# A change to a kernel

A Trainium2 kernel in raw Bass. Each change is traced through the code before it is run; then its result is given, and at the end why.

## The kernel

This version passes the check below. Parts that the changes do not touch are left out, as marked.

~~~python
from contextlib import ExitStack
import numpy as np
import concourse.bass as bass
from concourse import mybir
F32 = mybir.dt.float32
BF16 = mybir.dt.bfloat16
U32 = mybir.dt.uint32
ALU = mybir.AluOpType
ACT = mybir.ActivationFunctionType
AX = mybir.AxisListType.X
P = 128
BATCH, SEQ = 2, 1024
TOKENS = BATCH * SEQ
NT = TOKENS // P
TPB = SEQ // P
BANK = 512
# ... lines 17 to 34 left out
    def sb(self, name, shape, dt=F32):
        return self.ctx.enter_context(self.nc.sbuf_tensor(f"{self.name}_{name}", shape, dt))
    def ps(self, name, banks, dt=F32):
        return self.ctx.enter_context(self.nc.psum_tensor(f"{self.name}_{name}", [P, banks, BANK], dt))
    def sem(self, name):
        self.sems.append(self.ctx.enter_context(self.nc.semaphore(f"{self.name}_{name}")))
        return self.sems[-1]
# ... lines 42 to 45 left out
        self.eng, self.sem, self.n = eng, sem, 0
    def step(self, ins):
        ins.then_inc(self.sem, 1)
        self.n += 1
        self.eng.wait_ge(self.sem, self.n)
# ... lines 51 to 55 left out
        block = ph.block()
        @block.sync
        def _(sp):
            sp.dma_start(m.X[:], dram["x"].rearrange("b (t p) d -> p (b t) d", p=P)).then_inc(loaded, 16)
            sp.wait_ge(loaded, 16)
        @block.vector
        def _(dve):
            chain = Chain(dve, made)
            nc.vector.memset(m.ones[:], 1.0)
            nc.vector.memset(m.neghalf[:], -0.5)
            chain.step(nc.vector.memset(m.blockdiag[:], 0.0))
            for h in range(2):
                nc.vector.memset(m.blockdiag[64 * h:64 * h + 64, 64 * h:64 * h + 64], 1.0)
# ... lines 69 to 90 left out
def norm_phase(nc, m, name, add, norm, out=None):
# ... lines 92 to 98 left out
        stat_done, aggr_done, var_done, rstd_done, shift_done, norm_done, own_done = (
            [ph.sem(f"{s}{k}") for k in range(2)] for s in ("stat", "aggr", "var", "rstd", "shift", "norm", "own"))
        x_added = ph.sem("x_added")
        turn_done = ph.sem("turn_done")
        turn_kept = ph.sem("turn_kept")
        block = ph.block()
# ... lines 105 to 163 left out
        def _(pool):
            for k, q in ORDER:
                pool.wait_ge(var_done[k], q + 1)
                nc.gpsimd.tensor_tensor(rstd[:, k, 4 * q:4 * q + 4], rstd[:, k, 4 * q:4 * q + 4], m.neghalf[:, 0:4],
                                        ALU.pow).then_inc(rstd_done[k], 1)
# ... lines 169 to 184 left out
        def _(pe):
            if norm:
                for t in range(NT):
                    wait_normalised(pe, 1, t)
                    nc.tensor.transpose(turned[:, t // 4, t % 4 * P:(t % 4 + 1) * P], m.XN[:, t, :],
                                        m.ident[:]).then_inc(turn_done, 1)
        @block.sync
        def _(sp):
            if out is not None:
                rows = out.rearrange("b (t p) d -> p (b t) d", p=P)
                for half in range(2):
                    tiles = slice(half * TPB, (half + 1) * TPB)
                    sp.wait_ge(x_added, (half + 1) * TPB)
                    sp.dma_start(rows[:, tiles, :], m.X[:, tiles, :]).then_inc(m.stored, 16)
                sp.wait_ge(m.stored, 32)
class Memory:
    def __init__(self, nc, ctx):
        def sb(name, shape, dt=F32):
            return ctx.enter_context(nc.sbuf_tensor(name, shape, dt))
        self.X = sb("X", [P, NT, P])
        self.XN = sb("XN", [P, NT, P])
        self.Y = sb("Y", [P, NT, P])
        self.HT = sb("HT", [P, TOKENS])
        self.ident = sb("ident", [P, P])
# ... lines 209 to 219 left out
        self.wsem = [ctx.enter_context(nc.semaphore(f"weights_loaded_{i}")) for i in range(8)]
# ... lines 221 to 239 left out
    views, at = {}, s % 2 * WPART[0]
    for name, rows, n in PACKS[s]:
# ... lines 242 to 246 left out
        at = s % 2 * WPART[0]
# ... lines 248 to 266 left out
        select = ph.sb("select", [48, 16, 64], BF16)
# ... lines 268 to 277 left out
        block = ph.block()
        UNITS = [(t, half) for t in range(TPB) for half in range(2)]
        @block.sync
        def _(sp):
            load_weights(sp, m, dram, s + 1)
# ... lines 283 to 350 left out
                def spread(u):
                    half, c = u // 8, u % 8
                    if c == 0:
                        pe.wait_ge(S["zt_kept"], 2 * b + half + 1)
                    if u >= 2:
                        pe.wait_ge(S["qz_done"], 16 * b + u - 1)
                    nc.tensor.matmul(proj[:, 2 + u % 2, :], select[:, 2 * c:2 * c + 2, :].rearrange("p h d -> p (h d)"),
                                     zT[:, half, :], start=True, stop=True).then_inc(S["spread_done"], 1)
# ... lines 359 to 522 left out
def small_head_attention(nc, m, dram, s, router):
    w = weight_views(m, s)
    with ExitStack() as keep:
        def kept(name, shape, dt):
            return keep.enter_context(nc.sbuf_tensor(name, shape, dt))
# ... lines 528 to 530 left out
        with Phase(nc, "hprep") as ph:
# ... lines 532 to 535 left out
            bias = ph.sb("bias", [P, 384])
            proj = ph.ps("proj", 2)
            turned = ph.ctx.enter_context(nc.psum_tensor("hprep_turned", [P, 2, 1024], BF16))
# ... lines 539 to 543 left out
            def _(sp):
                load_weights(sp, m, dram, s + 1)
# ... lines 546 to 645 left out
            outT = ph.sb("outT", [P, BANK])
# ... lines 647 to 814 left out
class Router:
    def __init__(self, nc, ctx):
        def sb(name, shape, dt=F32):
            return ctx.enter_context(nc.sbuf_tensor(f"router_{name}", shape, dt))
# ... lines 819 to 840 left out
def top2_experts(nc, m, dram, s, router):
    w = weight_views(m, s)
    E = 8
# ... lines 844 to 848 left out
        select = ph.sb("select", [24, E, P], BF16)
        scaled = ph.sb("scaled", [P, 3, BANK])
        spread = ph.ps("spread", 2)
# ... lines 852 to 854 left out
        gt_done, gt_kept, pt_done, pt_kept, sel_done, spread_done, scaled_done, used, y_done = (
            ph.sem(x) for x in ("gt_done", "gt_kept", "pt_done", "pt_kept", "sel_done", "spread_done", "scaled_done",
                                "used", "y_done"))
        block = ph.block()
        @block.gpsimd
        def _(pool):
            nc.gpsimd.memset(select[:], 0.0).then_inc(sel_done, 1)
            for r in range(3):
                pool.wait_ge(sel_done, r + 1)
                nc.gpsimd.affine_select(out=select[:], in_=select[:], compare_op=ALU.not_equal, fill=1.0, base=-8 * r,
                                        pattern=[[-1, E], [0, P]], channel_multiplier=1).then_inc(sel_done, 1)
# ... lines 866 to 906 left out
        def _(act):
            for c in range(4):
                act.wait_ge(gt_done, 4 * (c + 1))
                nc.scalar.activation(gT[:, c * BANK:(c + 1) * BANK], turned[0:8, c % 2, :], ACT.Copy).then_inc(gt_kept, 1)
            for half in range(2):
                act.wait_ge(pt_done, half + 1)
                nc.scalar.activation(partsT[:, half * 1024:(half + 1) * 1024], turnedb[0:24, 0, :],
                                     ACT.Copy).then_inc(pt_kept, 1)
# ... lines 915 to 931 left out
        last = nc.vector.max(out=top[:, g, :], in_=gates[:, g, :])
    chain.step(last)
    for g in range(NT):
        last = nc.vector.max_index(where[:, g, :], top[:, g, :], gates[:, g, :])
# ... lines 936 to 946 left out
def causal_attention(nc, m, dram, s, name, groups, heads, scale, out_proj):
    w = weight_views(m, s)
    D = P // heads
    GROUPS = [(b, c) for b in range(BATCH) for c in range(groups)]
# ... lines 951 to 965 left out
        for part in range(6):
# ... lines 967 to 983 left out
    EVENTS = schedule()
# ... lines 985 to 987 left out
    with Phase(nc, name) as ph:
# ... lines 989 to 1001 left out
        misc_done, misc_kept, s_done, negmax_done, exp_done, t_done, t_kept, pv_done, chain_sem = (
            ph.sem(x) for x in ("misc_done", "misc_kept", "s_done", "negmax_done", "exp_done", "t_done", "t_kept",
                                "pv_done", "chain"))
        block = ph.block()
# ... lines 1006 to 1008 left out
        def _(sp):
            load_weights(sp, m, dram, s + 1)
# ... lines 1011 to 1101 left out
        def _(dve):
            chain = Chain(dve, chain_sem)
            for what, idx, k in EVENTS:
# ... lines 1105 to 1123 left out
                elif what == "values":
# ... lines 1125 to 1130 left out
                    else:
                        to = m.Y[:, GROUPS[g][0] * TPB + i, :]
# ... lines 1133 to 1144 left out
def swiglu_experts(nc, m, dram, s):
    w = weight_views(m, s)
    E, IC = 8, 4
    UNITS = [(tc, e, ic) for tc in range(NT // 4) for e in range(E) for ic in range(IC)]
    with Phase(nc, "swiglu") as ph:
# ... lines 1150 to 1157 left out
        silu = ph.sb("silu", [P, 2, BANK])
# ... lines 1159 to 1162 left out
        (router_done, chain_sem, exp_in, exp_out, gu_done, silu_done, hid_done, down_done, y_done) = (
            ph.sem(x) for x in ("router_done", "chain", "exp_in", "exp_out", "gu_done", "silu_done", "hid_done",
                                "down_done", "y_done"))
        block = ph.block()
        @block.sync
        def _(sp):
            load_weights(sp, m, dram, s + 1)
# ... lines 1170 to 1173 left out
                last = nc.tensor.matmul(router[:, 0, 8 * g:8 * g + 8], m.HT[:, g * P:(g + 1) * P], w["gate"], start=True,
                                        stop=True)
# ... lines 1176 to 1198 left out
        def _(act):
            act.wait_ge(exp_in, 1)
            nc.scalar.activation(gates[:], gates[:], ACT.Exp).then_inc(exp_out, 1)
            for n in range(len(UNITS)):
                act.wait_ge(gu_done, 2 * n + 1)
                if n >= 2:
                    act.wait_ge(hid_done, n - 1)
                nc.scalar.activation(silu[:, n % 2, :], gate_up[:, 2 * (n % 2), :], ACT.Silu).then_inc(silu_done, 1)
# ... lines 1207 to 1245 left out
HID = 341
# ... lines 1247 to 1249 left out
def shift_tokens(nc, m, name, Z, ZS):
    with Phase(nc, name) as ph:
        moved, kept, first = ph.sem("moved"), ph.sem("kept"), ph.sem("first")
        block = ph.block()
        @block.vector
        def _(dve):
            nc.vector.tensor_copy(ZS[:, :, 0:WIN], Z[:, :, 0:WIN]).then_inc(kept, 1)
        @block.gpsimd
        def _(pool):
            for b in range(BATCH):
                nc.gpsimd.memset(ZS[0:1, b * TPB, WIN:P], 0.0).then_inc(first, 1)
        @block.sync
        def _(sp):
            sp.dma_start(ZS[1:P, :, WIN:P], Z[0:P - 1, :, WIN:P]).then_inc(moved, 16)
            for b in range(BATCH):
                t = b * TPB
                sp.dma_start(ZS[0:1, t + 1:t + TPB, WIN:P], Z[P - 1:P, t:t + TPB - 1, WIN:P]).then_inc(moved, 16)
            sp.wait_ge(moved, 16 * (1 + BATCH))
def rotary_scale_phase(nc, m, w, l, tables, scaled):
    with Phase(nc, f"tables{l}") as ph:
        rows = ph.ps("rows", 1)
        spread = ph.sb("spread", [P, 2, 64])
        rows_done, spread_done = ph.sem("rows_done"), ph.sem("spread_done")
        done = ph.sem("done")
        block = ph.block()
        @block.tensor
        def _(pe):
            for k, name in enumerate(("qscale", "kscale")):
                last = nc.tensor.matmul(rows[:, 0, 64 * k:64 * k + 64], m.ones[0:1, :], w[name][:, 64 * l:64 * l + 64],
                                        start=True, stop=True)
            last.then_inc(rows_done, 1)
# ... lines 1281 to 1311 left out
        block = ph.block()
# ... lines 1313 to 1420 left out
        def _(pool):
            for i in range(TPB):
                pool.wait_ge(clamp_done, i + 1)
                nc.gpsimd.tensor_tensor(rnorm[:, i % 2, :], rnorm[:, i % 2, :], m.neghalf[:], ALU.pow).then_inc(rnorm_done, 1)
                pool.wait_ge(cs_done, 3 * i + 3)
                if i >= 3:
                    pool.wait_ge(t_done, 2 * (i - 3) + 1)
                nc.gpsimd.tensor_tensor(rotated[:, i % 3, 0, :], cospart[:, i % 2, 0, :], sinpart[:, i % 2, 0, :],
                                        ALU.add).then_inc(addq_done, 1)
def local_attention(nc, m, w, l, b, Z, qT, kT, v, qnorm, band_first):
    with Phase(nc, f"local{l}{b}") as ph:
# ... lines 1432 to 1442 left out
        (s_done, chain_sem, negmax_done, exp_done, t_done, t_kept, pv_done, o_done, ot_done, ot_kept, y_done, z_done) = (
            ph.sem(x) for x in ("s_done", "chain", "negmax_done", "exp_done", "t_done", "t_kept", "pv_done", "o_done",
                                "ot_done", "ot_kept", "y_done", "z_done"))
        block = ph.block()
# ... lines 1447 to 1452 left out
        def _(pe):
# ... lines 1454 to 1475 left out
            def values(n):
# ... lines 1477 to 1480 left out
                for hh, (c, j) in enumerate(HEADS):
                    h = 2 * (2 * q4 + c) + j
                    to = outp[:, 0, 64 * h:64 * h + 64]
# ... lines 1484 to 1512 left out
        def _(act):
            def keep(n):
                if n >= 2:
                    act.wait_ge(pv_done, n - 1)
                for pair in range(2):
                    e = 2 * n + pair
                    act.wait_ge(t_done, e + 1)
                    to, src = probsT[:, n % 2, 2 * pair:2 * pair + 2, :], turned[:, e % 2, :].rearrange("p (k q) -> p k q", k=2)
                    nc.scalar.activation(to[:, :, 0:P], src[:, :, 0:P], ACT.Copy)
                    nc.scalar.activation(to[0:WIN, :, P:2 * P], src[0:WIN, :, P:2 * P], ACT.Copy).then_inc(t_kept, 1)
            for n in range(N + 2):
                if n >= 2:
                    keep(n - 2)
                if n < N:
# ... lines 1527 to 1532 left out
                    for hh, (c, j) in enumerate(HEADS):
                        h = 2 * (2 * q4 + c) + j
                        nc.scalar.activation(probs[:, n % 3, hh, :], score_at(n, c, j), ACT.Exp,
                                             bias=negmax[:, n % 3, hh:hh + 1], scale=qnorm[:, i, h:h + 1],
# ... lines 1537 to 1580 left out
def gated_mlp(nc, m, w, l, Z, ZS, into):
    with Phase(nc, f"mlp{l}") as ph:
# ... lines 1583 to 1595 left out
        block = ph.block()
# ... lines 1597 to 1600 left out
        ROWS = [P, P, HID - 2 * P]
# ... lines 1602 to 1640 left out
        def _(pool):
            for q in range(NT // 4):
                pool.wait_ge(var_done, q + 1)
                nc.gpsimd.tensor_tensor(rstd[:, 4 * q:4 * q + 4], rstd[:, 4 * q:4 * q + 4], m.neghalf[:, 0:4],
                                        ALU.pow).then_inc(rstd_done, 1)
        @block.scalar
        def _(act):
# ... lines 1648 to 1652 left out
            for n, (tc, c) in enumerate(UNITS):
# ... lines 1654 to 1657 left out
                nc.scalar.activation(gelu[0:r, n % 2, :], agp[0:r, 2 * (n % 2) + 1, :], ACT.Gelu,
                                     bias=b1[0:r, 3 + c:4 + c]).then_inc(gelu_done, 1)
        @block.tensor
        def _(pe):
# ... lines 1662 to 1668 left out
            def project(tc):
# ... lines 1670 to 1672 left out
                for j in range(4):
                    to = down[:, tc % 2, j * P:(j + 1) * P]
# ... lines 1675 to 1693 left out
def local_transformer(nc, m, dram, s):
    w = weight_views(m, s)
    with ExitStack() as keep:
        def kept(name, shape):
            return keep.enter_context(nc.sbuf_tensor(f"loc_{name}", shape, F32))
        ZS = kept("ZS", [P, NT, P])
        scaled = kept("scaled", [P, 4, TPB, 64])
        qT = kept("qT", [P, 4, SEQ])
        kT = kept("kT", [P, 4, WIN + SEQ])
        v = kept("v", [P, TPB + 1, BANK])
        qnorm = kept("qnorm", [P, TPB, 8])
        band_first = kept("band_first", [P, SPAN])
        Z = m.XN
        with Phase(nc, "locfirst") as ph:
            copied = ph.sem("copied")
            block = ph.block()
            @block.sync
            def _(sp):
                sp.wait_ge(m.wsem[s], 16)
                load_weights(sp, m, dram, s + 1)
            @block.gpsimd
            def _(pool):
                nc.gpsimd.tensor_copy(band_first[:, WIN:SPAN], m.band[:, WIN:SPAN]).then_inc(copied, 1)
                nc.gpsimd.memset(band_first[:, 0:WIN], NEG).then_inc(copied, 1)
        tables = [w[k] for k in ("cosq", "sinq", "cosk", "sink")]
        for l in range(LAYERS):
            rotary_scale_phase(nc, m, w, l, tables, scaled)
            for b in range(BATCH):
                rotary_qkv(nc, m, w, l, b, Z, scaled, qT, kT, v, qnorm)
                local_attention(nc, m, w, l, b, Z, qT, kT, v, qnorm, band_first)
            shift_tokens(nc, m, f"shift{l}", Z, ZS)
# ... lines 1725 to 1731 stand in the diff
        mv = ph.sb("mv", [P, NT, 2])
# ... lines 1733 to 1741 stand in the diff
            sp.wait_ge(m.wsem[s], 16)
            load_weights(sp, m, dram, s + 1)
        @block.gpsimd
        def _(pool):
            for q in range(G):
# ... lines 1747 to 1752 stand in the diff
                if q < G:
                    for t in range(4 * q, 4 * q + 4):
                        nc.vector.bn_stats(stats[:, t, :], m.XN[:, t, :]).then_inc(stat_done, 1)
                    for t in range(4 * q, 4 * q + 4):
                        dve.wait_ge(stat_done, t + 1)
# ... lines 1758 to 1761 left out
                if q >= 1:
                    four = slice(4 * q - 4, 4 * q)
                    dve.wait_ge(rstd_done, q)
                    nc.vector.scalar_tensor_tensor(out=shift[:, four], in0=mv[:, four, 0], scalar=-1.0,
                                                   in1=rstd[:, four], op0=ALU.mult, op1=ALU.mult).then_inc(shift_done, 1)
                    dve.wait_ge(shift_done, q)
                    for t in (4 * q - 3, 4 * q - 1):
                        nc.vector.tensor_scalar(U[:, t, :], m.XN[:, t, :], rstd[:, t:t + 1], shift[:, t:t + 1], ALU.mult,
                                                ALU.add).then_inc(own_done, 1)
            dve.wait_ge(m.wsem[s], 16)
            for r in range(3):
                nc.vector.tensor_copy(Wx3[:, :, 2 * NS * r:2 * NS * (r + 1)],
                                      w["Wx"].rearrange("p (q n) -> p q n", n=RANK + 2 * NS)[:, :, RANK:RANK + 2 * NS]
                                      ).then_inc(x_done, 1)
            dve.wait_ge(a_done, 1)
            nc.vector.tensor_scalar(negA[:], negA[:], -1.0, None, ALU.mult).then_inc(neg_done, 1)
        @block.scalar
        def _(act):
            act.wait_ge(m.wsem[s], 16)
            nc.scalar.activation(negA[:], w["Alog"], ACT.Exp).then_inc(a_done, 1)
            for q in range(G):
                act.wait_ge(shift_done, q + 1)
# ... lines 1784 to 1798 stand in the diff
        rest = ph.sb("rest", [96, SEQ])
# ... lines 1800 to 1812 stand in the diff
        @block.tensor
        def _(pe):
            for half in range(2):
                for j in range(4):
                    i = 4 * half + j
                    t = b * TPB + (i if d == 0 else TPB - 1 - i)
                    to = dbl[:, half, j * P:(j + 1) * P]
                    if d == 0:
                        last = nc.tensor.transpose(to, U[:, t, :], m.ident[:])
# ... lines 1822 to 1835 stand in the diff
                    q = (NCH * d + ch) * (RANK + 2 * NS)
                    last = nc.tensor.matmul(dbl[0:RANK, 2 * half, :], w["Wx"][:, q:q + RANK], rhs[ch], start=(ch == 0),
                                            stop=(ch == NCH - 1))
                last.then_inc(dbl_done, 1)
                for ch in range(NCH):
# ... lines 1841 to 1847 stand in the diff
                                     dt[:, part(half)], start=True, stop=True).then_inc(dl_done, 1)
# ... lines 1849 to 1883 stand in the diff
            for ch in range(NCH):
                nc.scalar.activation(soft[:, 2 * ch:2 * ch + 2, :], soft[:, 2 * ch:2 * ch + 2, :], ACT.Ln,
                                     bias=1.0).then_inc(ln_done, 1)
        if (d, b) == (0, 0):
            @block.gpsimd
            def _(pool):
                nc.gpsimd.memset(select[:], 0.0).then_inc(sel_done, 1)
                for r in range(3):
                    pool.wait_ge(sel_done, r + 1)
                    nc.gpsimd.affine_select(out=select[:], in_=select[:], compare_op=ALU.not_equal, fill=1.0,
                                            base=-32 * r, pattern=[[-1, 2 * NS], [0, P]],
                                            channel_multiplier=1).then_inc(sel_done, 1)
        @block.vector
        def _(dve):
            chain = Chain(dve, chain_sem)
            nc.vector.memset(padded[:, :, 0:TAPS - 1], 0.0).then_inc(padded_clear, 1)
            for half in range(2):
# ... lines 1901 to 1917 stand in the diff
                at = part(half)
                chain.step(nc.vector.tensor_copy(bchi[:, at], src))
# ... lines 1920 to 1925 stand in the diff
                for k in range(NCH * half, NCH * half + NCH):
                    ch = DELTAS[k][0]
                    dve.wait_ge(dl_done, k + 1)
                    dve.wait_ge(abs_done, k + 1)
                    nc.vector.tensor_scalar(delta[:, ch, at], ring[:, 2 * ch + half, :], bdt[:, ch:ch + 1], 0.0,
                                            ALU.add, ALU.max).then_inc(relu_done, 1)
            dve.wait_ge(relu_done, 4)
            for ch in range(NCH):
                dve.wait_ge(ln_done, ch + 1)
# ... lines 1935 to 1992 stand in the diff
                                                stop=(ch == NCH - 1))
# ... lines 1994 to 2004 stand in the diff
                for half in range(2):
                    for j in range(4):
                        i = TPB - 1 - (4 * half + j)
                        last = nc.tensor.matmul(bspread[:, half, j * P:(j + 1) * P], back[:, i, :], m.flip[:],
                                                start=True, stop=True)
# ... lines 2010 to 2072 stand in the diff
                nc.vector.scalar_tensor_tensor(out=outT[:, d, at:at + BANK], in0=bspread[:, half, :],
                                               scalar=w["bout"][:, d:d + 1], in1=m.HT[:, at:at + BANK], op0=ALU.add,
                                               op1=ALU.add).then_inc(fin, 1)
def mamba_gate(nc, m, w, outT):
    with Phase(nc, "mgate") as ph:
        total = ph.sb("total", [P, 2, BANK])
        gate = ph.sb("gate", [P, 2, BANK])
        mixed = ph.sb("mixed", [P, 2, BANK])
        gv = ph.ps("gv", 4)
        turned = ph.ps("turned", 2)
        chain_sem, gv_done, gate_done, mixed_done, turn_done, y_done = (
            ph.sem(x) for x in ("chain", "gv_done", "gate_done", "mixed_done", "turn_done", "y_done"))
        block = ph.block()
        CH = NT // 4
        def keep(act, c):
            act.wait_ge(turn_done, c + 1)
            nc.scalar.activation(m.Y[:, 4 * c:4 * c + 4, :].rearrange("p t n -> p (t n)"), turned[:, c % 2, :],
                                 ACT.Copy).then_inc(y_done, 1)
        @block.tensor
        def _(pe):
            def turn(c):
                pe.wait_ge(mixed_done, c + 1)
                if c >= 2:
                    pe.wait_ge(y_done, c - 1)
# ... lines 2097 to 2112 left out
        def _(act):
            for c in range(CH):
# ... lines 2115 to 2117 left out
                nc.scalar.activation(gate[:, c % 2, :], gv[:, 2 * (c % 2), :], ACT.Sigmoid,
                                     bias=w["bg"][:, 0:1]).then_inc(gate_done, 1)
# ... lines 2120 to 2123 left out
        def _(dve):
            chain = Chain(dve, chain_sem)
            for c in range(CH):
                tot, mix = total[:, c % 2, :], mixed[:, c % 2, :]
                chain.step(nc.vector.tensor_tensor(tot, outT[:, 0, c * BANK:(c + 1) * BANK],
                                                   outT[:, 1, c * BANK:(c + 1) * BANK], ALU.add))
                dve.wait_ge(gv_done, 2 * c + 2)
                if c >= 2:
                    dve.wait_ge(turn_done, c - 1)
# ... lines 2133 to 2135 left out
                chain.step(nc.vector.tensor_tensor(mix, mix, gate[:, c % 2, :], ALU.mult))
                chain.step(nc.vector.tensor_tensor(mix, mix, tot, ALU.add))
                nc.vector.tensor_scalar(mix, mix, 0.5, None, ALU.mult).then_inc(mixed_done, 1)
def bidirectional_mamba(nc, m, dram, s):
    w = weight_views(m, s)
    with ExitStack() as keep:
        def kept(name, shape, dt=F32):
            return keep.enter_context(nc.sbuf_tensor(f"mamba_{name}", shape, dt))
        xc = kept("xc", [P, NCH, SEQ])
        sz = kept("sz", [P, NCH, SEQ])
        delta = kept("delta", [P, NCH, SEQ])
        du = kept("du", [P, NCH, SEQ])
        BC3 = kept("BC3", [96, SEQ], BF16)
        select = kept("select", [96, 2 * NS, P], BF16)
# ... lines 2150 to 2160 stand in the diff
    E, G, PERG, CH = 32, 8, 4, 16
    UNITS = [(tc, c) for tc in range(NT // 4) for c in range(CH + 1)]
    with Phase(nc, "grouped") as ph:
        scores = ph.sb("scores", [P, NT, E])
        biased = ph.sb("biased", [P, NT, E])
# ... lines 2166 to 2177 left out
        select = ph.sb("select", [96, CH, P], BF16)
        silu = ph.sb("silu", [P, 2, BANK])
        wide_ones = ph.sb("wide_ones", [1, BANK])
        gated = ph.sb("gated", [P, 2, BANK])
        hidden = ph.sb("hidden", [P, 3, BANK])
        gate_up = ph.ps("gate_up", 4)
        spread = ph.ps("spread", 2)
        down = ph.ps("down", 1)
        turned = ph.ctx.enter_context(nc.psum_tensor("grouped_turned", [P, 1, 1024], BF16))
# ... lines 2187 to 2191 left out
        block = ph.block()
# ... lines 2193 to 2206 left out
            nc.tensor.matmul(down[:, 0, 0:E], m.ones[0:1, :], w["bias"], start=True, stop=True).then_inc(bias_done, 1)
            for g in range(NT):
                last = nc.tensor.matmul(spread[:, 0, E * g:E * (g + 1)], m.HT[:, g * P:(g + 1) * P], w["gate"],
                                        start=True, stop=True)
# ... lines 2211 to 2343 left out
            def _(sp):
                load_weights(sp, m, dram, S0)
# ... lines 2346 to 2350 left out
    half = np.arange(0, 64, 2, dtype=np.float32)
# ... lines 2352 to 2366 left out
    at = 0
    for name, rows, n in PACKS[s]:
# ... lines 2369 to 2420 left out
def kernel(**inputs):
# ... lines 2422 to 2428 left out
    dram = {k: nc.dram_tensor(f"in_{k}_dram", a.shape, mybir.dt.from_np(a.dtype), kind="ExternalInput").ap()
# ... lines 2430 to 2435 left out
~~~

## The check

Each version is built for the chip and then run in the instruction-level simulator with its race detector on. The run must end, and the outputs must be finite and agree with the reference within bounds. A version can fail by a data race, a semaphore race, a deadlock, NaN or inf, wrong values, a read of memory that it has not written, or a refusal by the build. The simulator fills memory that was never written with NaN and refuses most reads of bytes that still belong to an earlier tile.

## Change 1, to the kernel above

~~~diff
--- before.py
+++ after.py
@@ -1725,7 +1725,7 @@
             gated_mlp(nc, m, w, l, Z, ZS, m.Y if l == 1 else Z)
 DI, NS, RANK, TAPS = 256, 16, 64, 4
 NCH = DI // P
-def mamba_setup(nc, m, dram, s, w, U, negA, Wx3):
+def mamba_setup(nc, m, dram, s, w, U, negA, Wx3, taps):
     G = NT // 4
     with Phase(nc, "msetup") as ph:
         stats = ph.sb("stats", [P, NT, 6])
@@ -1733,9 +1733,9 @@
         rstd = ph.sb("rstd", [P, NT])
         shift = ph.sb("shift", [P, NT])
         (a_done, neg_done, x_done, stat_done, aggr_done, var_done, rstd_done, shift_done, norm_done,
-         own_done) = (
+         own_done, taps_done) = (
             ph.sem(x) for x in ("a_done", "neg_done", "x_done", "stat_done", "aggr_done", "var_done",
-                                "rstd_done", "shift_done", "norm_done", "own_done"))
+                                "rstd_done", "shift_done", "norm_done", "own_done", "taps_done"))
         block = ph.block()
         @block.sync
         def _(sp):
@@ -1747,6 +1747,10 @@
                 pool.wait_ge(var_done, q + 1)
                 nc.gpsimd.tensor_tensor(rstd[:, 4 * q:4 * q + 4], rstd[:, 4 * q:4 * q + 4], m.neghalf[:, 0:4],
                                         ALU.pow).then_inc(rstd_done, 1)
+            pool.wait_ge(m.wsem[s], 16)
+            for q in range(2 * NCH * TAPS):
+                nc.gpsimd.tensor_tensor(taps[:, q, :], m.ident[:], w["convw"][:, q:q + 1].broadcast_to([P, P]),
+                                        ALU.mult).then_inc(taps_done, 1)
         @block.vector
         def _(dve):
             for q in range(G + 1):
@@ -1784,15 +1788,16 @@
                 for t in (4 * q, 4 * q + 2):
                     nc.scalar.activation(U[:, t, :], m.XN[:, t, :], ACT.Identity, bias=shift[:, t:t + 1],
                                          scale=rstd[:, t:t + 1]).then_inc(norm_done, 1)
-def mamba_front(nc, m, w, d, b, U, xc, sz, delta, du, BC3, Wx3, select):
+def mamba_front(nc, m, w, d, b, U, xc, sz, delta, du, BC3, Wx3, select, taps, rows, crows):
     INS = [(0, 0), (1, 0), (0, 1), (1, 1), (2, 0), (2, 1), (3, 0), (3, 1)]
     CONVS = DELTAS = [(0, 0), (1, 0), (0, 1), (1, 1)]
+    EVENTS = [("in", u) for u in range(6)] + [("conv", 0), ("conv", 1), ("in", 6), ("in", 7), ("conv", 2), ("conv", 3)]
+    kept_at = {e: k + 1 for k, e in enumerate(EVENTS)}
     def part(half):
         return slice(half * BANK, (half + 1) * BANK)
     with Phase(nc, f"front{d}{b}") as ph:
         UT = ph.sb("UT", [P, SEQ])
         padded = ph.sb("padded", [P, NCH, TAPS - 1 + SEQ])
-        conv = ph.sb("conv", [P, NCH, SEQ])
         dt = ph.sb("dt", [RANK, SEQ])
         bchi = ph.sb("bchi", [96, SEQ], BF16)
         bcmid = ph.sb("bcmid", [96, SEQ], BF16)
@@ -1800,13 +1805,18 @@
         soft = ph.sb("soft", [P, 4, BANK])
         ring = ph.ps("ring", 4)
         dbl = ph.ps("dbl", 4)
-        (turn_done, turn_kept, padded_clear, in_done, in_kept, conv_sem, conv_done, xc_done, dbl_done, dt_kept, dl_done,
-         relu_done, abs_done, exp_done, ln_done, delta_done, chain_sem) = (
-            ph.sem(x) for x in ("turn_done", "turn_kept", "padded_clear", "in_done", "in_kept", "conv_sem", "conv_done",
-                                "xc_done", "dbl_done", "dt_kept", "dl_done", "relu_done", "abs_done", "exp_done",
-                                "ln_done", "delta_done", "chain"))
-        sel_done = ph.sem("sel_done")
+        (turn_done, turn_kept, padded_clear, ring_done, ring_kept, dbl_done, dt_kept, rows_kept, dl_done,
+         relu_done, abs_done, exp_done, ln_done, chain_sem) = (
+            ph.sem(x) for x in ("turn_done", "turn_kept", "padded_clear", "ring_done", "ring_kept",
+                                "dbl_done", "dt_kept", "rows_kept", "dl_done", "relu_done", "abs_done", "exp_done",
+                                "ln_done", "chain"))
+        sel_done, split_done, moved = ph.sem("sel_done"), ph.sem("split_done"), ph.sem("moved")
         block = ph.block()
+        @block.sync
+        def _(sp):
+            sp.wait_ge(rows_kept, 2)
+            sp.dma_start(crows, rows[NS:2 * NS, :]).then_inc(moved, 16)
+            sp.wait_ge(moved, 16)
         Win = w["Win"][:, 2 * DI * d:2 * DI * (d + 1)]
         bin_ = w["bin"][:, 4 * d:4 * (d + 1)]
         bdt = w["bdt"][:, 2 * d:2 * (d + 1)]
@@ -1822,14 +1832,25 @@
                     else:
                         last = nc.tensor.matmul(to, U[:, t, :], m.flip[:], start=True, stop=True)
                 last.then_inc(turn_done, 1)
-            for u, (c, half) in enumerate(INS):
-                pe.wait_ge(turn_kept, half + 1)
-                if u >= 4:
-                    pe.wait_ge(in_kept, u - 3)
-                nc.tensor.matmul(ring[:, u % 4, :], Win[:, c * P:(c + 1) * P], UT[:, part(half)], start=True,
-                                 stop=True).then_inc(in_done, 1)
+            for k, (what, u) in enumerate(EVENTS):
+                if k >= 4:
+                    pe.wait_ge(ring_kept, k - 3)
+                if what == "in":
+                    c, half = INS[u]
+                    pe.wait_ge(turn_kept, half + 1)
+                    nc.tensor.matmul(ring[:, k % 4, :], Win[:, c * P:(c + 1) * P], UT[:, part(half)], start=True,
+                                     stop=True).then_inc(ring_done, 1)
+                else:
+                    ch, half = CONVS[u]
+                    pe.wait_ge(padded_clear, 1)
+                    pe.wait_ge(ring_kept, kept_at["in", u])
+                    for j in range(TAPS):
+                        last = nc.tensor.matmul(ring[:, k % 4, :], taps[:, (NCH * d + ch) * TAPS + j, :],
+                                                padded[:, ch, half * BANK + j:(half + 1) * BANK + j], start=(j == 0),
+                                                stop=(j == TAPS - 1))
+                    last.then_inc(ring_done, 1)
             for half in range(2):
-                pe.wait_ge(xc_done, NCH * (half + 1))
+                pe.wait_ge(ring_kept, kept_at["conv", NCH * half + 1])
                 pe.wait_ge(turn_kept, 2)
                 rhs = [xc[:, ch, part(half)] for ch in range(NCH)]
                 for ch in range(NCH):
@@ -1841,7 +1862,7 @@
                     last = nc.tensor.matmul(dbl[0:96, 2 * half + 1, :], Wx3[:, NCH * d + ch, :], rhs[ch],
                                             start=(ch == 0), stop=(ch == NCH - 1))
                 last.then_inc(dbl_done, 1)
-                pe.wait_ge(in_kept, 8)
+                pe.wait_ge(ring_kept, len(EVENTS))
                 pe.wait_ge(dt_kept, half + 1)
                 for ch in range(NCH):
                     nc.tensor.matmul(ring[:, 2 * ch + half, :], w["Wdt"][:, DI * d + ch * P:DI * d + (ch + 1) * P],
@@ -1849,35 +1870,41 @@
         @block.scalar
         def _(act):
             act.wait_ge(padded_clear, 1)
-            for u, (c, half) in enumerate(INS):
-                act.wait_ge(in_done, u + 1)
+            cb = w["convb"][:, NCH * d:NCH * (d + 1)]
+            for k, (what, u) in enumerate(EVENTS):
+                act.wait_ge(ring_done, k + 1)
+                if what == "conv":
+                    ch, half = CONVS[u]
+                    nc.scalar.activation(xc[:, ch, part(half)], ring[:, k % 4, :], ACT.Silu,
+                                         bias=cb[:, ch:ch + 1]).then_inc(ring_kept, 1)
+                    continue
+                c, half = INS[u]
                 if c < NCH:
                     nc.scalar.activation(padded[:, c, TAPS - 1 + half * BANK:TAPS - 1 + (half + 1) * BANK],
-                                         ring[:, u % 4, :], ACT.Identity, bias=bin_[:, c:c + 1]).then_inc(in_kept, 1)
+                                         ring[:, k % 4, :], ACT.Identity, bias=bin_[:, c:c + 1]).then_inc(ring_kept, 1)
                 else:
-                    nc.scalar.activation(sz[:, c - NCH, part(half)], ring[:, u % 4, :], ACT.Silu,
-                                         bias=bin_[:, c:c + 1]).then_inc(in_kept, 1)
-            def silu(k):
-                ch, half = CONVS[k]
-                act.wait_ge(conv_done, k + 1)
-                nc.scalar.activation(xc[:, ch, part(half)], conv[:, ch, part(half)], ACT.Silu).then_inc(xc_done, 1)
+                    nc.scalar.activation(sz[:, c - NCH, part(half)], ring[:, k % 4, :], ACT.Silu,
+                                         bias=bin_[:, c:c + 1]).then_inc(ring_kept, 1)
             def keep_dt(half):
                 act.wait_ge(dbl_done, 2 * half + 1)
                 nc.scalar.activation(dt[:, part(half)], dbl[0:RANK, 2 * half, :], ACT.Copy).then_inc(dt_kept, 1)
+            def keep_rows(half):
+                act.wait_ge(dbl_done, 2 * half + 2)
+                act.wait_ge(split_done, half + 1)
+                nc.scalar.activation(rows[:, part(half)], dbl[0:2 * NS, 2 * half + 1, :], ACT.Copy).then_inc(rows_kept, 1)
             def absolute(k):
                 ch, half = DELTAS[k]
                 act.wait_ge(dl_done, k + 1)
                 nc.scalar.activation(soft[:, 2 * ch + half, :], ring[:, 2 * ch + half, :], ACT.Abs,
                                      bias=bdt[:, ch:ch + 1]).then_inc(abs_done, 1)
-            for k in range(3):
-                silu(k)
             keep_dt(0)
-            silu(3)
             absolute(0)
             absolute(1)
             keep_dt(1)
             absolute(2)
             absolute(3)
+            keep_rows(0)
+            keep_rows(1)
             act.wait_ge(abs_done, 4)
             nc.scalar.activation(soft[:], soft[:], ACT.Exp, scale=-1.0).then_inc(exp_done, 1)
             act.wait_ge(exp_done, 1)
@@ -1901,17 +1928,6 @@
                 dve.wait_ge(turn_done, half + 1)
                 nc.vector.tensor_scalar(UT[:, half * BANK:(half + 1) * BANK], dbl[:, half, :], w["lnw"][:, d:d + 1],
                                         w["lnb"][:, d:d + 1], ALU.mult, ALU.add).then_inc(turn_kept, 1)
-            for k, (ch, half) in enumerate(CONVS):
-                dve.wait_ge(in_kept, k + 1)
-                taps = w["convw"][:, (NCH * d + ch) * TAPS:(NCH * d + ch + 1) * TAPS]
-                cb = w["convb"][:, NCH * d + ch:NCH * d + ch + 1]
-                to = conv[:, ch, part(half)]
-                tap = [padded[:, ch, half * BANK + j:(half + 1) * BANK + j] for j in range(TAPS)]
-                chain.step(nc.vector.tensor_scalar(to, tap[0], taps[:, 0:1], cb, ALU.mult, ALU.add))
-                for j in range(1, TAPS):
-                    chain.step(nc.vector.scalar_tensor_tensor(out=to, in0=tap[j], scalar=taps[:, j:j + 1], in1=to,
-                                                              op0=ALU.mult, op1=ALU.add))
-                dve.sem_inc(conv_done, 1)
             for half in range(2):
                 dve.wait_ge(dbl_done, 2 * half + 2)
                 src = dbl[0:96, 2 * half + 1, :]
@@ -1920,6 +1936,7 @@
                 chain.step(nc.vector.tensor_tensor(rest[:, at], src, bchi[:, at], ALU.subtract))
                 chain.step(nc.vector.tensor_copy(bcmid[:, at], rest[:, at]))
                 chain.step(nc.vector.tensor_tensor(rest[:, at], rest[:, at], bcmid[:, at], ALU.subtract))
+                dve.sem_inc(split_done, 1)
                 nc.vector.tensor_copy(BC3[0:32, at], bchi[0:32, at])
                 nc.vector.tensor_copy(BC3[32:64, at], bcmid[32:64, at])
                 chain.step(nc.vector.tensor_copy(BC3[64:96, at], rest[64:96, at]))
@@ -1935,58 +1952,63 @@
                 chain.step(nc.vector.tensor_tensor(delta[:, ch, :], delta[:, ch, :],
                                                    soft[:, 2 * ch:2 * ch + 2, :].rearrange("p u t -> p (u t)"), ALU.add))
                 chain.step(nc.vector.tensor_tensor(du[:, ch, :], delta[:, ch, :], xc[:, ch, :], ALU.mult))
-def mamba_scan(nc, m, w, d, b, xc, sz, delta, du, BC3, select, negA, outT):
-    LAST = NCH * NS - 1
-    STATES, DECAYS = 6, 3
+def mamba_scan(nc, m, w, d, b, xc, sz, delta, du, BC3, select, negA, outT, crows):
+    K = NCH * NS
+    STATES, ROWS = 6, 4
     with Phase(nc, f"scan{d}{b}") as ph:
-        decay = ph.sb("decay", [P, DECAYS, SEQ])
         state = ph.sb("state", [P, STATES, SEQ])
         crow = ph.sb("crow", [P, 2, SEQ])
-        back = decay[:, 0, :].rearrange("p (t n) -> p t n", t=TPB)
+        spare = m.XN[:].rearrange("p (a t) n -> p a (t n)", a=2)
+        back = m.XN[:, 0:TPB, :]
+        decay = ph.ps("decay", 4)
         bspread = ph.ps("bspread", 2)
-        cspread = ph.ps("cspread", 2)
-        yacc = ph.ps("yacc", 4)
-        (b_done, c_done, c_kept, dec_done, in_done, scan_done, hc_done, y_used, y_done, hc_last, gate_sem, gated, out_done, back_kept,
-         flip_done, fin) = (
-            ph.sem(x) for x in ("b_done", "c_done", "c_kept", "dec_done", "in_done", "scan_done", "hc_done", "y_used", "y_done",
+        yacc = ph.ps("yacc", 2)
+        (b_done, c_loaded, dec_done, in_done, scan_done, hc_done, y_used, hc_last, gate_sem, gated,
+         out_done, back_kept, flip_done, fin) = (
+            ph.sem(x) for x in ("b_done", "c_loaded", "dec_done", "in_done", "scan_done", "hc_done", "y_used",
                                 "hc_last", "gate_sem", "gated", "out_done", "back_kept", "flip_done", "fin"))
         block = ph.block()
         Wout = w["Wout"][:, NCH * P * d:NCH * P * (d + 1)]
+        def decay_of(k):
+            return decay[:, 2 * (k % 2):2 * (k % 2) + 2, :].rearrange("p a t -> p (a t)")
+        def crow_of(k):
+            return crow[:, k % ROWS, :] if k % ROWS < 2 else spare[:, k % ROWS - 2, :]
+        @block.sync
+        def _(sp):
+            for k in range(K):
+                if k >= ROWS:
+                    sp.wait_ge(hc_done, k - ROWS + 1)
+                sp.dma_start(crow_of(k),
+                             crows[k % NS:k % NS + 1, :].broadcast_to([P, SEQ])).then_inc(c_loaded, 16)
         @block.tensor
         def _(pe):
-            def spread(n):
-                for to, q, done in ((bspread, n, b_done), (cspread, NS + n, c_done)):
-                    if n >= 1:
-                        if done is b_done:
-                            pe.wait_ge(in_done, 2 * n)
-                        else:
-                            pe.wait_ge(c_kept, n)
-                    for half in range(2):
-                        last = nc.tensor.matmul(to[:, half, :], select[:, q, :], BC3[:, half * BANK:(half + 1) * BANK],
-                                                start=True, stop=True)
-                    last.then_inc(done, 1)
-            def accumulate(n):
-                for ch in range(NCH):
-                    k = NCH * n + ch
-                    if k == LAST:
-                        pe.wait_ge(hc_last, 1)
-                        pe.wait_ge(hc_done, LAST)
-                    else:
-                        pe.wait_ge(hc_done, k + 1)
-                    for half in range(2):
-                        last = nc.tensor.matmul(yacc[:, 2 * ch + half, :], m.ident[:],
-                                                state[:, k % STATES, half * BANK:(half + 1) * BANK], start=(n == 0),
-                                                stop=(n == NS - 1))
-                    last.then_inc(y_used, 1)
-            for n in range(NS):
-                spread(n)
-                if n >= 2:
-                    accumulate(n - 2)
-            accumulate(NS - 2)
-            accumulate(NS - 1)
+            def spread(k):
+                if k >= 1:
+                    pe.wait_ge(in_done, k)
+                for half in range(2):
+                    last = nc.tensor.matmul(bspread[:, half, :], select[:, k % NS, :],
+                                            BC3[:, half * BANK:(half + 1) * BANK], start=True, stop=True)
+                last.then_inc(b_done, 1)
+            def accumulate(k):
+                if k == K - 1:
+                    pe.wait_ge(hc_last, 1)
+                pe.wait_ge(hc_done, min(k + 1, K - 1))
+                if k == NS:
+                    pe.wait_ge(gate_sem, 2)
+                for half in range(2):
+                    last = nc.tensor.matmul(yacc[:, half, :], m.ident[:],
+                                            state[:, k % STATES, half * BANK:(half + 1) * BANK], start=(k % NS == 0),
+                                            stop=(k % NS == NS - 1))
+                last.then_inc(y_used, 1)
+            for k in range(K):
+                spread(k)
+                if k >= 3:
+                    accumulate(k - 3)
+            for k in range(K - 3, K):
+                accumulate(k)
             if d == 0:
                 for half in range(2):
-                    pe.wait_ge(gated, NCH * (half + 1))
+                    pe.wait_ge(gated, NCH + half + 1)
                     for ch in range(NCH):
                         last = nc.tensor.matmul(bspread[:, half, :], Wout[:, ch * P:(ch + 1) * P],
                                                 du[:, ch, half * BANK:(half + 1) * BANK], start=(ch == 0),
@@ -1994,11 +2016,11 @@
                     last.then_inc(flip_done, 1)
             else:
                 for half in range(2):
-                    pe.wait_ge(gated, NCH * (half + 1))
+                    pe.wait_ge(gated, NCH + half + 1)
                     for j in range(4):
                         i = 4 * half + j
                         for ch in range(NCH):
-                            last = nc.tensor.matmul(cspread[:, half, j * P:(j + 1) * P], du[:, ch, i * P:(i + 1) * P],
+                            last = nc.tensor.matmul(decay[:, half, j * P:(j + 1) * P], du[:, ch, i * P:(i + 1) * P],
                                                     Wout[:, ch * P:(ch + 1) * P], start=(ch == 0), stop=(ch == NCH - 1))
                     last.then_inc(out_done, 1)
                 pe.wait_ge(back_kept, 2)
@@ -2010,63 +2032,67 @@
                     last.then_inc(flip_done, 1)
         @block.scalar
         def _(act):
-            for k in range(NCH * NS):
-                n, ch = k // NCH, k % NCH
-                if k >= DECAYS:
-                    act.wait_ge(scan_done, k - DECAYS + 1)
+            for k in range(K):
+                ch, n = k // NS, k % NS
+                if k >= 2:
+                    act.wait_ge(scan_done, k - 1)
                 a = (NCH * d + ch) * NS + n
-                nc.scalar.activation(decay[:, k % DECAYS, :], delta[:, ch, :], ACT.Exp,
+                nc.scalar.activation(decay_of(k), delta[:, ch, :], ACT.Exp,
                                      scale=negA[:, a:a + 1]).then_inc(dec_done, 1)
-                if ch == 0:
-                    act.wait_ge(c_done, n + 1)
-                    if n >= 2:
-                        act.wait_ge(hc_done, 2 * (n - 1))
-                    nc.scalar.activation(crow[:, n % 2, :], cspread[:].rearrange("p a t -> p (a t)"),
-                                         ACT.Copy).then_inc(c_kept, 1)
         @block.gpsimd
         def _(pool):
-            for k in range(LAST):
-                n = k // NCH
+            for k in range(K - 1):
+                pool.wait_ge(c_loaded, 16 * (k + 1))
                 pool.wait_ge(scan_done, k + 1)
-                pool.wait_ge(c_kept, n + 1)
-                nc.gpsimd.tensor_tensor(state[:, k % STATES, :], crow[:, n % 2, :], state[:, k % STATES, :],
+                nc.gpsimd.tensor_tensor(state[:, k % STATES, :], crow_of(k), state[:, k % STATES, :],
                                         ALU.mult).then_inc(hc_done, 1)
         @block.vector
         def _(dve):
-            for n in range(NS):
-                for ch in range(NCH):
-                    k = NCH * n + ch
-                    if k >= STATES:
-                        dve.wait_ge(y_used, k - STATES + 1)
-                    dve.wait_ge(b_done, n + 1)
-                    nc.vector.tensor_tensor(state[:, k % STATES, :], bspread[:].rearrange("p a t -> p (a t)"), du[:, ch, :],
-                                            ALU.mult).then_inc(in_done, 1)
-                for ch in range(NCH):
-                    k = NCH * n + ch
-                    dve.wait_ge(in_done, k + 1)
-                    dve.wait_ge(dec_done, k + 1)
-                    nc.vector.tensor_tensor_scan(state[:, k % STATES, :], decay[:, k % DECAYS, :],
-                                                 state[:, k % STATES, :], 0.0, ALU.mult, ALU.add).then_inc(scan_done, 1)
-            dve.wait_ge(scan_done, NCH * NS)
-            dve.wait_ge(c_kept, NS)
-            nc.vector.tensor_tensor(state[:, LAST % STATES, :], crow[:, (NS - 1) % 2, :], state[:, LAST % STATES, :],
-                                    ALU.mult).then_inc(hc_last, 1)
-            dve.wait_ge(y_used, NCH * NS)
+            def enter(k):
+                if k >= STATES:
+                    dve.wait_ge(y_used, k - STATES + 1)
+                dve.wait_ge(b_done, k + 1)
+                nc.vector.tensor_tensor(state[:, k % STATES, :], bspread[:].rearrange("p a t -> p (a t)"),
+                                        du[:, k // NS, :], ALU.mult).then_inc(in_done, 1)
+            def scan(k):
+                dve.wait_ge(in_done, k + 1)
+                dve.wait_ge(dec_done, k + 1)
+                nc.vector.tensor_tensor_scan(state[:, k % STATES, :], decay_of(k), state[:, k % STATES, :], 0.0,
+                                             ALU.mult, ALU.add).then_inc(scan_done, 1)
+            def skip(ch, half):
+                at = slice(half * BANK, (half + 1) * BANK)
+                nc.vector.scalar_tensor_tensor(out=du[:, ch, at], in0=xc[:, ch, at],
+                                               scalar=w["D"][:, NCH * d + ch:NCH * d + ch + 1],
+                                               in1=yacc[:, half, :], op0=ALU.mult, op1=ALU.add).then_inc(gate_sem, 1)
+            def gate(ch, half):
+                at = slice(half * BANK, (half + 1) * BANK)
+                dve.wait_ge(gate_sem, NCH * ch + half + 1)
+                nc.vector.tensor_tensor(du[:, ch, at], du[:, ch, at], sz[:, ch, at], ALU.mult).then_inc(gated, 1)
+            enter(0)
+            for k in range(K):
+                if k + 1 < K:
+                    enter(k + 1)
+                scan(k)
+                if k == NS + 2:
+                    dve.wait_ge(y_used, NS)
+                    for half in range(2):
+                        skip(0, half)
+                    for half in range(2):
+                        gate(0, half)
+            dve.wait_ge(scan_done, K)
+            dve.wait_ge(c_loaded, 16 * K)
+            nc.vector.tensor_tensor(state[:, (K - 1) % STATES, :], crow_of(K - 1),
+                                    state[:, (K - 1) % STATES, :], ALU.mult).then_inc(hc_last, 1)
+            dve.wait_ge(y_used, K)
             for half in range(2):
-                at = slice(half * BANK, (half + 1) * BANK)
-                for ch in range(NCH):
-                    nc.vector.scalar_tensor_tensor(out=du[:, ch, at], in0=xc[:, ch, at],
-                                                   scalar=w["D"][:, NCH * d + ch:NCH * d + ch + 1],
-                                                   in1=yacc[:, 2 * ch + half, :], op0=ALU.mult,
-                                                   op1=ALU.add).then_inc(gate_sem, 1)
-                for ch in range(NCH):
-                    dve.wait_ge(gate_sem, NCH * half + ch + 1)
-                    nc.vector.tensor_tensor(du[:, ch, at], du[:, ch, at], sz[:, ch, at], ALU.mult).then_inc(gated, 1)
+                skip(1, half)
+            for half in range(2):
+                gate(1, half)
             if d == 1:
                 for half in range(2):
                     dve.wait_ge(out_done, half + 1)
                     nc.vector.tensor_copy(back[:, 4 * half:4 * half + 4, :].rearrange("p t n -> p (t n)"),
-                                          cspread[:, half, :]).then_inc(back_kept, 1)
+                                          decay[:, half, :]).then_inc(back_kept, 1)
             for half in range(2):
                 dve.wait_ge(flip_done, half + 1)
                 at = b * SEQ + half * BANK
@@ -2150,11 +2176,15 @@
         negA = kept("negA", [P, 2 * NCH * NS])
         Wx3 = kept("Wx3", [P, 2 * NCH, 96])
         outT = kept("outT", [P, 2, TOKENS])
-        mamba_setup(nc, m, dram, s, w, m.Y, negA, Wx3)
+        taps = kept("taps", [P, 2 * NCH * TAPS, P])
+        rows = kept("rows", [2 * NS, SEQ])
+        crows = nc.dram_tensor("mamba_crows", [2 * BATCH, NS, SEQ], F32).ap()
+        mamba_setup(nc, m, dram, s, w, m.Y, negA, Wx3, taps)
         for d in range(2):
             for b in range(BATCH):
-                mamba_front(nc, m, w, d, b, m.Y, xc, sz, delta, du, BC3, Wx3, select)
-                mamba_scan(nc, m, w, d, b, xc, sz, delta, du, BC3, select, negA, outT)
+                mamba_front(nc, m, w, d, b, m.Y, xc, sz, delta, du, BC3, Wx3, select, taps, rows,
+                            crows[BATCH * d + b])
+                mamba_scan(nc, m, w, d, b, xc, sz, delta, du, BC3, select, negA, outT, crows[BATCH * d + b])
         mamba_gate(nc, m, w, outT)
 def grouped_experts(nc, m, dram, s):
     w = weight_views(m, s)
~~~

### Trace

1. Hunks in order.
- `mamba_setup`: new argument `taps`, semaphore `taps_done`, 16 GpSimd products into `taps[:, q, :]`.
- `mamba_front`, top: `EVENTS` of 12 entries over ring banks `k % 4`; `conv` dropped; `in_kept`, `conv_done` and `xc_done` replaced by `ring_kept`; a new sync block stores `rows[16:32]` to `crows`.
- `mamba_front`, PE: four accumulating tap matmuls per conv. ACT: Silu from the ring with bias `cb`, plus `keep_rows`. DVE: conv removed, `split_done` added.
- `mamba_scan`: channel-major order with K = 32; decay in PSUM (4 banks), `bspread` 2, `yacc` 2; C rows arrive by DMA into 4 slots (2 in `crow`, 2 in `m.XN`) on the one semaphore `c_loaded`; gating split by channel; `back` moved to `m.XN`.
- `bidirectional_mamba`: `taps` 8 KiB and `rows` 4 KiB kept; DRAM tensor `crows` [4, 16, 1024].

2. Are the taps right? `taps[:, q, :] = ident * convw[:, q]` is a diagonal stationary operand, so each matmul scales partition p by its own tap. The index `(NCH * d + ch) * TAPS + j` is the one the removed DVE code used. GpSimd waits on `m.wsem[s]` first. Nothing waits on `taps_done`, but the readers are in a later phase; existing `norm_done` and `own_done` likewise have no printed in-phase wait. The phase-end code is left out.

3. Ring slots. Event k waits `ring_kept >= k - 3`, meaning event k-4 has left the bank: k=4 needs 1, k=11 needs 8. ACT evacuates in the same order. Could PE and ACT block each other? All 12 PE events depend only on `turn_kept`, `padded_clear` and earlier evacuations, so no cycle forms.

4. Does a conv read its input too early? Conv 0 (k=6) reads padded columns j to 511+j, up to 514. Input 0 wrote 3..514 and DVE cleared 0..2. The waits are `padded_clear` 1 and `kept_at["in", 0]` = 1. Conv 2 reads 512..1026, written by inputs 0 and 2; `ring_kept >= 3` covers both. Conv 3 needs 4. The bias, formerly added by DVE, is now in the Silu. Values agree.

5. The x projections: half 0 waits for `kept_at["conv", 1]` = 8, half 1 for 12, which covers both channels of `xc`. Delta matmuls reuse ring banks after `ring_kept` 12. The waits removed with DVE's conv have these replacements.

6. `keep_rows`. ACT reads dbl bank 1 or 3, which DVE also reads. `split_done` follows chained steps, after the subtraction that is the last reader of `src`. DVE's half-1 delta work needs `abs_done` 3 and 4, which ACT issues before `keep_rows(0)`, so there is no cycle. SP waits `rows_kept` 2, stores, and waits `moved` 16 before the phase ends; the scan's DRAM reads follow.

7. Space. Front: taps 8192 + rows 4096 + UT 4096 + padded 8216 + dt 4096 + bchi 2048 + bcmid 2048 + rest 4096 + soft 8192 = 45080 bytes. The old scan took 12288 + 24576 + 8192 = 45056; the new one takes 12288 + 24576 + 8192, the same. By these sizes the front now takes 24 bytes more than the old scan; the absolute total cannot be formed, since weight sizes are left out. PSUM in the scan is 4 + 2 + 2 = 8 banks.

8. Scan pipeline. DVE runs enter(0), then enter(k+1), scan(k). Enter(6) waits `y_used` 1, from accumulate(0), which PE issues after spread(3). That needs `hc_done` 1 from GpSimd's product 0, which follows scan(0), long issued. At k=18 DVE waits `y_used` 16: accumulate(15) follows spread(18), which needs `in_done` 18. Enter(19) needs spread(19), issued after accumulate(15). Accumulate(16) waits `gate_sem` 2 from the two skips at k=18, and enter(20) comes after those. No deadlock.

9. Operands. The scan has decay in PSUM and state in SBUF: one PSUM input, which the Trainium skill's PSUM page allows VectorE. `skip` reads `yacc` only from PSUM. Decay slot k waits `scan_done >= k - 1`, so scan(k-2) has finished with those two banks. `gated` reaches 2 from channel 0, then 3 and 4, matching `NCH + half + 1`. For d = 1 decay banks 0 and 1 are rewritten after all scans.

10. `m.XN`: setup read it in an earlier phase. `back` covers tiles 0..7, which is C slot 2. Its last user is product 30, and `y_used` 32 is after `hc_done` 31, so that reuse is ordered. Whether `mamba_gate` reads XN stands in left-out lines.

11. C-row DMAs. SP runs
`if k >= ROWS: sp.wait_ge(hc_done, k - ROWS + 1)`
then `sp.dma_start(crow_of(k), ...).then_inc(c_loaded, 16)`. For k = 0, 1, 2, 3 there is no wait, so four transfers are in flight on one semaphore, worth 64 together. GpSimd at k=0 runs `pool.wait_ge(c_loaded, 16 * (k + 1))`, a wait for 16. Must that 16 come from transfer 0?

12. The DMA page of the Trainium skill states that each participating engine posts its own +1, that completion is not FIFO per issuing engine, and that with two DMAs sharing one semaphore a wait for 16·(k+1) can pass before DMA k has landed. Here 10 increments of transfer 0 and 6 of transfer 1 meet the wait, with part of `crow[:, 0, :]` unwritten. Does another line close it? Pool's other wait, `scan_done >= k + 1`, descends from `b_done`, `in_done` and `dec_done`; none involves a C-row transfer. SP never waits on `c_loaded`.

13. Middle trip: k=4 is issued after `hc_done` 1 while 1, 2, 3 may still fly, and pool's wait for 32 can be met by increments of 2, 3 or 4. Only the last wait, `c_loaded >= 16 * K` = 512, needs everything. Elsewhere the printed code waits for totals: `moved` 48 after three transfers, and separate `wsem` entries. For `stored` it waits 32 after two. The partial waits are new.

14. Weighing: front, gating, slot reuse and bank use close. The open place is `c_loaded`: an intermediate threshold over four concurrent transfers, present on the first trip of the first scan regardless of timing. The unordered read of `crow` is the same fault's data side, but the wait itself is ambiguous and is met first. The forecast is a semaphore race at GpSimd's first wait on `c_loaded`.

Verdict before the run: it fails with a semaphore race (chance of passing: 8 in 100).

### Result

The version failed with a semaphore race.

~~~text
SemaphoreRace: Pool (I-32668) waits for semaphore $228 scan00_c_loaded >= 16, which can be met by SP (I-32340) (incremented it to 16) and also by SP (I-32343) (incremented it to 64): on hardware the wait may pass after either.
~~~

## Trying a fix

Steps 11 to 13 found it: `scan00_c_loaded >= 16` at Pool is step 11's first wait, and SP's increments to 16 and 64 belong to different transfers among its four. Each of the `ROWS` slots needs its own semaphore, counted by use, for Pool and the last product.

~~~diff
--- before.py
+++ after.py
@@ -1964,7 +1964,8 @@
         bspread = ph.ps("bspread", 2)
         yacc = ph.ps("yacc", 2)
-        (b_done, c_loaded, dec_done, in_done, scan_done, hc_done, y_used, hc_last, gate_sem, gated,
+        c_loaded = [ph.sem(f"c_loaded{r}") for r in range(ROWS)]
+        (b_done, dec_done, in_done, scan_done, hc_done, y_used, hc_last, gate_sem, gated,
          out_done, back_kept, flip_done, fin) = (
-            ph.sem(x) for x in ("b_done", "c_loaded", "dec_done", "in_done", "scan_done", "hc_done", "y_used",
+            ph.sem(x) for x in ("b_done", "dec_done", "in_done", "scan_done", "hc_done", "y_used",
                                 "hc_last", "gate_sem", "gated", "out_done", "back_kept", "flip_done", "fin"))
         block = ph.block()
@@ -1980,5 +1981,5 @@
                     sp.wait_ge(hc_done, k - ROWS + 1)
                 sp.dma_start(crow_of(k),
-                             crows[k % NS:k % NS + 1, :].broadcast_to([P, SEQ])).then_inc(c_loaded, 16)
+                             crows[k % NS:k % NS + 1, :].broadcast_to([P, SEQ])).then_inc(c_loaded[k % ROWS], 16)
         @block.tensor
         def _(pe):
@@ -2043,5 +2044,5 @@
         def _(pool):
             for k in range(K - 1):
-                pool.wait_ge(c_loaded, 16 * (k + 1))
+                pool.wait_ge(c_loaded[k % ROWS], 16 * (k // ROWS + 1))
                 pool.wait_ge(scan_done, k + 1)
                 nc.gpsimd.tensor_tensor(state[:, k % STATES, :], crow_of(k), state[:, k % STATES, :],
@@ -2081,5 +2082,5 @@
                         gate(0, half)
             dve.wait_ge(scan_done, K)
-            dve.wait_ge(c_loaded, 16 * K)
+            dve.wait_ge(c_loaded[(K - 1) % ROWS], 16 * (K // ROWS))
             nc.vector.tensor_tensor(state[:, (K - 1) % STATES, :], crow_of(K - 1),
                                     state[:, (K - 1) % STATES, :], ALU.mult).then_inc(hc_last, 1)
~~~

Transfer k + 4 is issued after `hc_done` k + 1, which follows Pool's wait for transfer k, so one slot's semaphore never has two transfers in flight. DVE's wait is for 128 on slot 3, all eight of its transfers. The scan now takes 17 semaphores, as many as the front, so the count should fit. Memory is unchanged. The residual risk is a fault in the gating, PSUM or DRAM handover that the first message hid. Chance of passing: 87 in 100.

The patched version passed the check.

The run confirms that four slot semaphores clear the reported race and that nothing else fails this check; it was not run on a chip. The patch cures the fault and keeps four transfers ahead of GpSimd. It gives up no overlap and spends three more semaphores per scan. That the count would fit was partly a guess, since the phase code stands in left-out lines. The try's "needs its own semaphore" is too strict. If SP waited for each transfer before it issued the next, the race would also go, but only one transfer could be in flight at a time.

## Why change 1 failed

The rule is in the Trainium skill's DMA page: up to 16 engines finish independently, so when two transfers in flight share a semaphore, a wait for a partial total can pass before the earlier one has landed. Before the change no DMA was involved: ScalarE copied each C row out of PSUM and counted it in `c_kept`. A chip could now multiply by a partly written `crow` row, though this was not run on one.

The trace in hindsight. The forecast was right. Steps 11 and 12 decided it, and the arithmetic of both holds, as does step 13's wait of 32 at k = 1. Step 12's "none involves a C-row transfer" is true only of the early trips: from k = 3 on, `scan_done >= k + 1` comes after `enter(4)`, whose `b_done` 5 follows `accumulate(0)` and so `hc_done` 1 and GpSimd's own wait on `c_loaded`. The first trip, which decides, is unaffected. The patched version settles the open doubts about ring slots, scan order, PSUM operands and the reuse of `m.XN`, as far as this check goes. Step 2's phase-end ordering for `taps_done`, step 7's absolute space total and step 10's remark on `mamba_gate` rested on left-out lines. No second fault showed.

To carry over. When a change streams DMAs into several slots ahead of their consumer, count how many can be in flight on each semaphore. A wait for a partial total is safe only if each increment that it does not count is ordered after that wait, or after the increments that it counts. One semaphore per slot, with reuse held until the consumer has waited, gives that order.
